# A change to a kernel

A Trainium2 kernel in Tile. Each change is traced through the code before it is run; then its result is given, and at the end why.

## The kernel

This version passes the check below.

~~~python
import math
from contextlib import ExitStack
import concourse.bass as bass
import concourse.tile as tile
from concourse import mybir
from concourse.bass import ds
from concourse.masks import make_identity
from concourse._compat import with_exitstack
F32 = mybir.dt.float32
I32 = mybir.dt.int32
I16 = mybir.dt.int16
BF16 = mybir.dt.bfloat16
U8 = mybir.dt.uint8
AF = mybir.ActivationFunctionType
OP = mybir.AluOpType
AX = mybir.AxisListType
ENG = mybir.EngineType
PSUM = bass.MemoryType.PSUM
P = 128
S = 64
V = 32
V3 = 3 * V
D = S + V3
TB = 5
BG = 25
EG = BG * TB * P
BT = 3
EB = BT * P
W = 16
Q = 4
KB = 4
SIDE = KB * BT
CT = 2 * SIDE
AHEAD = 3 * CT
NF = 4
OWN = 68
BATCH = 16
EVERY = 2
MARGIN = 128
NO = 16
NWT = 224
NPR = 2 * S + 3 * V3
ROWS = 4 * W
CYC = [(i, (i + 1) % 3, (i + 2) % 3) for i in range(3)]
PIECE = {k: n for n, k in enumerate(
    ("w2a", "w2b", "D0", "D1", "D2", "C0", "C1", "C2", "w1a", "w1b", "B0", "B1", "B2"))}
@with_exitstack
def gnn_kernel(
    ctx: ExitStack,
    tc: tile.TileContext,
    x,
    xs_t,
    xv_t,
    attr,
    src,
    dst,
    dst_b,
    ea,
    es_t,
    lin1_ws,
    lin1_wv,
    fc_w1,
    fc_w2,
    sc_ws,
    sc_wv,
    lin2_ws,
    lin2_wv,
    out,
):
    nc = tc.nc
    N = x.shape[0]
    NT = attr.shape[1]
    NP = NT * P
    G = src.shape[0]
    GT = src.shape[2]
    TT = G * GT
    NB = -(-TT // BT)
    RATE = round(N / NB)
    assert NP >= N - 1 + W
    consts = ctx.enter_context(tc.tile_pool(name="consts", bufs=1))
    dram = ctx.enter_context(tc.tile_pool(name="dram", bufs=1, space=bass.MemoryType.DRAM))
    h_tab = dram.tile([N, D], F32, name="h_tab")
    bounds = dram.tile([1, NB], I32, name="bounds")
    of_tile = dram.tile([1, NB * BT], I32, name="of_tile")
    least = dram.tile([1, 1], I32, name="least")
    in_order = ctx.enter_context(ExitStack())
    in_order.enter_context(tc.manual_schedule(
        engines={ENG.PE, ENG.DVE, ENG.Activation, ENG.Pool, ENG.SP}))
    rel = consts.tile([P, TT], I16, name="rel")
    rows = consts.tile([1, NB], I32, name="rows")
    early = consts.tile([1, 1], F32, name="early")
    zero = consts.tile([P, 1], F32, name="zero")
    nc.vector.memset(zero, 0.0)
    ones = consts.tile([1, P], F32, name="ones")
    nc.vector.memset(ones, 1.0)
    again = consts.tile([1, 1], I32, name="again")
    redo = consts.tile([1, 1], I32, name="redo")
    loads = ctx.enter_context(tc.tile_pool(name="loads", bufs=2))
    ends = ctx.enter_context(ExitStack())
    ends_pool = ends.enter_context(tc.tile_pool(name="ends", bufs=1))
    def quads(halves):
        out = []
        for t in range(0, max(halves), 2):
            out.append([(half, u) for u in range(t, t + 2) for half in range(2) if u < halves[half]])
        return out
    chunks = [(c, (SIDE, SIDE)) for c in range(0, TT - CT + 1, CT)]
    left = len(chunks) * CT
    if left < TT:
        assert BT <= TT - left < 2 * BT
        chunks.append((left, (BT, TT - left - BT)))
    def tile_of(c, half, u):
        t0, halves = chunks[c]
        return t0 + half * halves[0] + u
    steps = []
    for c, (_, halves) in enumerate(chunks):
        for i, slots in enumerate(quads(halves)):
            steps.append((c, i, [(tile_of(c, half, u), half, u) for half, u in slots]))
    slot_of = {}
    for _, _, tiles in steps:
        for t, _, _ in tiles:
            slot_of[t] = len(slot_of)
    aheads = {}
    def ahead(t):
        a0 = t // AHEAD * AHEAD
        if a0 not in aheads:
            n = min(AHEAD, TT - a0)
            idx = loads.tile([P, AHEAD], I32, name="idx")
            eat = loads.tile([P, AHEAD, 4], F32, name="eat")
            k = 0
            while k < n:
                g, u = divmod(a0 + k, GT)
                m = min(n - k, GT - u)
                nc.sync.dma_start(idx[:, k:k + m], src[g][:, u:u + m])
                nc.sync.dma_start(eat[:, k:k + m].rearrange("p t k -> p (t k)"),
                                  ea[g].rearrange("p t k -> p (t k)")[:, 4 * u:4 * (u + m)])
                k += m
            aheads[a0] = a0, idx, eat
        return aheads[a0]
    def index(t):
        a0, idx, _ = ahead(t)
        return idx[:, t - a0:t - a0 + 1]
    def by_slots(out, of, n, f):
        m = n // CT
        for u in range(SIDE if m else 0):
            o, i = out[:, 2 * u:2 * u + 1], of[:, u:u + 1]
            f(bass.AP(tensor=o.tensor, offset=o.offset,
                      ap=[o.ap[0], [CT * o.ap[1][0], m], [o.ap[1][0], 2], *o.ap[2:]]),
              bass.AP(tensor=i.tensor, offset=i.offset,
                      ap=[i.ap[0], [CT * i.ap[1][0], m], [SIDE * i.ap[1][0], 2], *i.ap[2:]]),
              u // BT, m)
        return m * CT
    def blocks_of(j):
        c, k = divmod(j, KB)
        n = -(-chunks[c][1][0] // BT)
        return 2 * KB * c + k, 2 * KB * c + n + k
    def in_pairs(a):
        return a.rearrange("o (c k h) -> o h c k", k=KB, h=2)
    ess = {}
    def load_chunk(c, queue=nc.sync):
        if c in ess:
            return
        t0, halves = chunks[c]
        es = ess[c] = loads.tile([2 * S, SIDE * P], F32, name="es")
        for half, n in enumerate(halves):
            to = es[half * S:(half + 1) * S]
            e0 = (t0 + half * halves[0]) * P
            queue.dma_start(to[:, :n * P], es_t[:, e0:e0 + n * P])
    ident = consts.tile([P, P], F32, name="ident")
    make_identity(nc, ident)
    iota_i = consts.tile([P, W], I32, name="iota_i")
    nc.gpsimd.iota(iota_i, pattern=[[1, W]], base=0, channel_multiplier=0)
    eps = consts.tile([P, 1], F32, name="eps")
    nc.vector.memset(eps, 1e-5)
    w1 = consts.tile([2 * S, 2 * S], F32, name="w1")
    nc.vector.memset(w1, 0.0)
    w2 = consts.tile([2 * S, 2, NWT], F32, name="w2")
    nc.vector.memset(w2, 0.0)
    l2 = consts.tile([P, 11, V3], F32, name="l2")
    nc.vector.memset(l2, 0.0)
    share = ends_pool.tile([1, NB], I32, name="share")
    even = NB // (2 * KB) * 2 * KB
    U = 4
    dt = ends_pool.tile([P, TT], I32, name="dt")
    base_f = ends_pool.tile([1, NB], F32, name="base_f")
    assert N % 4 == 0
    QN = N // 4
    CH = U * P
    starts = list(range(0, QN, CH))
    with tc.tile_pool(name="nodes", bufs=len(starts)) as nodes, tc.tile_pool(
        name="nodes_ps", bufs=6, space=PSUM
    ) as nps, tc.tile_pool(name="z_ps", bufs=2, space=PSUM) as zps:
        loaded = []
        def load(c0):
            cn = min(CH, QN - c0)
            xw = nodes.tile([P, 2, 2, CH], F32, name="xw")
            xz = nodes.tile([P, CH], F32, name="xz")
            for k, m in enumerate((xs_t, xv_t)):
                nc.sync.dma_start(xw[:, k, :, :cn],
                                  bass.AP(tensor=m.tensor, offset=m[0:1, c0:c0 + 1].offset,
                                          ap=[[2 * QN, P], [QN, 2], [1, cn]]))
            z = xv_t[2 * V:2 * V + 1, c0:c0 + 1]
            nc.sync.dma_start(xz[:, :cn], bass.AP(tensor=z.tensor, offset=z.offset,
                                                  ap=[[QN, P], [1, cn]]))
            loaded.append((c0, cn, xw, xz))
        load(starts[0])
        def spread(w, ap):
            return bass.AP(tensor=w.tensor, offset=w.offset, ap=[*ap, [1, w.shape[1]]])
        ws = ends_pool.tile([P, S], F32, name="ws")
        nc.scalar.dma_start(ws, spread(lin1_ws, [[S, S], [0, 2]]))
        wv = ends_pool.tile([P, V], F32, name="wv")
        for i in range(2):
            nc.scalar.dma_start(wv[i * S:(i + 1) * S], spread(lin1_wv, [[V, V], [0, 2]]))
        wz = ends_pool.tile([P, V], F32, name="wz")
        nc.scalar.dma_start(wz, spread(lin1_wv, [[V, V], [0, 4]]))
        NQ = -(-QN // P)
        at_q = ends_pool.tile([P, 4, NQ], F32, name="at_q")
        for q in range(4):
            t0, s = divmod(q * QN, P)
            nc.gpsimd.dma_start(at_q[:P - s, q], attr[s:, t0:t0 + NQ])
            if s:
                m = min(NQ, NT - t0 - 1)
                assert m == NQ or P - s >= QN - (NQ - 1) * P
                nc.gpsimd.dma_start(at_q[P - s:, q, :m], attr[:s, t0 + 1:t0 + 1 + m])
        nc.gpsimd.iota(share[:, :even], pattern=[[2 * KB * RATE, even // (2 * KB)], [RATE, KB], [KB * RATE, 2]],
                       base=0, channel_multiplier=0)
        nc.gpsimd.iota(share[:, even:], pattern=[[RATE, NB - even]], base=even * RATE, channel_multiplier=0)
        for c0 in starts[1:3]:
            load(c0)
        nc.scalar.dma_start(dt[0:1], dst[0:1])
        at = consts.tile([P, NT], F32, name="at")
        nc.scalar.dma_start(at, attr)
        for c0 in starts[3:]:
            load(c0)
        l1s = consts.tile([P, 2, S], F32, name="l1s")
        l1v = consts.tile([P, 2, 2, V], F32, name="l1v")
        l1z = consts.tile([P, 4, V], F32, name="l1z")
        halves = ends_pool.tile([P, 2], F32, name="halves")
        sides = ends_pool.tile([P, 2, 2], F32, name="sides")
        quarter = ends_pool.tile([P, 4], F32, name="quarter")
        nc.vector.tensor_reduce(halves, ident.rearrange("p (r h) -> p h r", h=2), AX.X, OP.add)
        nc.vector.tensor_scalar_mul(halves, halves, 1.0 / math.sqrt(S))
        nc.vector.tensor_mul(l1s, ws[:, None, :].to_broadcast([P, 2, S]),
                             halves[:, :, None].to_broadcast([P, 2, S]))
        nc.vector.tensor_reduce(sides, ident.rearrange("p (i r h) -> p h i r", i=2, h=2), AX.X, OP.add)
        nc.vector.tensor_scalar_mul(sides, sides, 1.0 / math.sqrt(V))
        nc.vector.tensor_mul(l1v, wv[:, None, None, :].to_broadcast([P, 2, 2, V]),
                             sides[:, :, :, None].to_broadcast([P, 2, 2, V]))
        nc.vector.tensor_reduce(quarter, ident.rearrange("p (c q) -> p q c", q=4), AX.X, OP.add)
        nc.vector.tensor_scalar_mul(quarter, quarter, 1.0 / math.sqrt(V))
        nc.vector.tensor_mul(l1z, wz[:, None, :].to_broadcast([P, 4, V]),
                             quarter[:, :, None].to_broadcast([P, 4, V]))
        scales = []
        def scale(most):
            for m, by in scales[:most]:
                nc.vector.tensor_scalar_mul(m, m, by)
            del scales[:most]
        def block_diagonal(name, w, n, scale, queue=nc.scalar):
            k = w.shape[0]
            m = consts.tile([n * k, n * k], F32, name=name)
            nc.vector.memset(m, 0.0)
            for i in range(n):
                queue.dma_start(m[i * k:(i + 1) * k, i * k:(i + 1) * k], w)
            if scale != 1.0:
                scales.append((m, scale))
            return m
        index(0)
        raw = ends_pool.tile([2 * S, NWT], F32, name="raw")
        for half in range(2):
            r = slice(half * S, (half + 1) * S)
            nc.sync.dma_start(w1[r, r], fc_w1)
            nc.sync.dma_start(raw[r], fc_w2)
        def bases():
            firsts = dt[0:1, 0:(even - 1) * BT + 1:BT].rearrange("o (c h k) -> o h c k", k=KB, h=2)
            for half in range(2):
                nc.vector.tensor_copy(in_pairs(rows[:, :even])[:, half], firsts[:, half])
            nc.vector.tensor_copy(rows[:, even:], dt[0:1, even * BT:(NB - 1) * BT + 1:BT])
            nc.vector.tensor_copy(base_f, rows)
            nc.vector.tensor_sub(share, rows, share)
            nc.vector.tensor_reduce(early, share, AX.X, OP.min)
            nc.vector.tensor_scalar(early, early, -float(MARGIN), None, op0=OP.is_lt)
        for c0, cn, xw, xz in loaded:
            if c0 == 3 * CH:
                bases()
            ht = nodes.tile([P, 4, U, D], F32, name="ht", bufs=3)
            pz = zps.tile([P, U, 4, V], F32, name="pz")
            b0 = c0 // P
            nb = -(-cn // P)
            for u in range(nb):
                c = slice(u * P, min(cn, (u + 1) * P))
                n = c.stop - c.start
                ps = nps.tile([P, 2, 2, 2, S], F32, name="hp")
                for s in range(2):
                    for k, m in enumerate((l1s.rearrange("p h c -> p (h c)"),
                                           l1v.rearrange("p h i c -> p (h i c)"))):
                        nc.tensor.matmul(ps[:n, :, s, k], xw[:, k, s, c], m, start=True, stop=True)
                nc.vector.tensor_mul(
                    ht[:n, :, u, :P], ps[:n].rearrange("p h s k c -> p (h s) (k c)"),
                    at_q[:n, :, b0 + u, None].to_broadcast([n, 4, P]))
                nc.tensor.matmul(pz[:n, u].rearrange("p q c -> p (q c)"), xz[:, c],
                                 l1z.rearrange("p q c -> p (q c)"), start=True, stop=True)
            n = min(cn, P)
            assert cn == nb * P or nb == 1
            nc.vector.tensor_mul(
                ht[:n, :, :nb, P:], pz[:n, :nb].rearrange("p u q c -> p q u c"),
                at_q[:n, :, b0:b0 + nb, None].to_broadcast([n, 4, nb, V]))
            for q in range(4):
                r0 = q * QN + c0
                (nc.sync if cn < CH else nc.gpsimd).dma_start(
                    h_tab[r0:r0 + cn, :].rearrange("(u p) d -> p u d", p=n), ht[:n, q, :nb])
    lo_ps = ends.enter_context(tc.tile_pool(name="lo_ps", bufs=1, space=PSUM))
    lo = lo_ps.tile([P, -(-NB // 512) * 512], F32, name="lo")
    for b0 in range(0, NB, 512):
        b1 = min(NB, b0 + 512)
        nc.tensor.matmul(lo[:, b0:b1], ones, base_f[:, b0:b1], start=True, stop=True)
    load_chunk(0, nc.gpsimd)
    nc.gpsimd.dma_start(dt, dst)
    half_at = consts.tile([P, NT], F32, name="half_at")
    nc.vector.tensor_scalar_mul(half_at, at, 0.5)
    iota = consts.tile([P, W], F32, name="iota")
    nc.vector.tensor_copy(iota, iota_i)
    for half in range(2):
        r = slice(half * S, (half + 1) * S)
        at_c = 0
        for a, b in ((64, 128), (0, 64), (192, 224), (160, 192), (128, 160)):
            nc.vector.tensor_scalar_mul(w2[r, half, at_c:at_c + b - a], raw[r, a:b], 1.0 / math.sqrt(64))
            at_c += b - a
    scs = consts.tile([S, V3], F32, name="scs")
    nc.sync.dma_start(scs, sc_ws)
    scv = block_diagonal("scv", sc_wv, 3, 1.0 / math.sqrt(V), nc.sync)
    al_s = 0.25 / math.sqrt(96)
    al_v = 0.25 / math.sqrt(128)
    maps = [("s", 0, ("w1a", "w1b"), lin2_ws, 0, 0, al_s)]
    maps += [("v", 0, (f"B{i}",), lin2_wv, S, i * V, al_v) for i in range(3)]
    for i, j, l in CYC:
        maps += [("s", 1 + i, (f"C{i}",), lin2_ws, S, 0, al_s / math.sqrt(3)),
                 ("v", 1 + i, ("w2a", "w2b"), lin2_wv, 0, i * V, al_v),
                 ("v", 1 + i, (f"D{j}",), lin2_wv, S + V, l * V, -al_v / math.sqrt(2)),
                 ("v", 1 + i, (f"D{l}",), lin2_wv, S + V, j * V, al_v / math.sqrt(2))]
    terms = {}
    for to, part, pieces, w, r0, c0, by in maps:
        for k, piece in enumerate(pieces):
            four, at_p = divmod(PIECE[piece], 4)
            if four == 3:
                at_p = 3 - (len(PIECE) - 1) % 4 + at_p
            m = terms.setdefault((to, part, four), len(terms))
            at_r = at_p * V
            r = l2[at_r:at_r + V, m, c0:c0 + w.shape[1]]
            nc.sync.dma_start(r, w[r0 + k * V:r0 + (k + 1) * V])
            scales.append((r, by))
    assert len(terms) == 11
    scales.append((scs, 1.0 / math.sqrt(S)))
    def relative(out, of, b0, m):
        l = lo[:, 2 * b0:2 * b0 + 1]
        nc.vector.tensor_tensor(
            out, of, bass.AP(tensor=l.tensor, offset=l.offset,
                             ap=[l.ap[0], [2 * KB * l.ap[1][0], m], [l.ap[1][0], 2]]), op=OP.subtract)
    for t in range(by_slots(rel, dt, TT, relative), TT):
        nc.vector.tensor_tensor(rel[:, slot_of[t]:slot_of[t] + 1], dt[:, t:t + 1],
                                lo[:, t // BT:t // BT + 1], op=OP.subtract)
    ends.close()
    sums = ctx.enter_context(tc.tile_pool(name="sums", bufs=1))
    acc = sums.tile([V3, 2, NP], F32, name="acc")
    ZP = 16
    assert NP % ZP == 0
    def clear(k):
        c = slice(k * (NP // ZP), (k + 1) * (NP // ZP))
        nc.scalar.copy(acc[:, :, c], zero[:V3, :, None].to_broadcast([V3, 2, NP // ZP]))
    class Banks:
        def __init__(self, pool, name, cols, bufs):
            self.tiles = [pool.tile([P, cols], F32, name=f"{name}{k}") for k in range(bufs)]
            self.next = 0
        def tile(self, shape, dtype, name, tag=None):
            t = self.tiles[self.next]
            self.next = (self.next + 1) % len(self.tiles)
            flat = t[:shape[0], :math.prod(shape[1:])]
            names = "abc"[:len(shape) - 1]
            return flat.rearrange(f"p ({' '.join(names)}) -> p {' '.join(names)}",
                                  **dict(zip(names[1:], shape[2:])))
    def hidden(pool, psum, es, halves, t0, n):
        ph = psum.tile([2 * S, Q * P], F32, name="ph", tag="misc")
        hid = pool.tile([2 * S, Q * P], F32, name="hid")
        ends = [max(0, min(n, m - t0)) for m in halves]
        assert ends[0] >= ends[1]
        for k, c0, c1 in ((2 * S, 0, ends[1]), (S, ends[1], ends[0])):
            if c1 > c0:
                c = slice(c0 * P, c1 * P)
                nc.tensor.matmul(ph[:k, c], w1[:k, :k], es[:k, t0 * P + c0 * P:t0 * P + c1 * P],
                                 start=True, stop=True)
                nc.scalar.activation(hid[:k, c], ph[:k, c], AF.Silu, scale=1.0 / math.sqrt(64))
        return hid
    def gather(pool, idx):
        hg = pool.tile([P, Q, D], F32, name="hg")
        for t, i in enumerate(idx):
            nc.gpsimd.indirect_dma_start(
                out=hg[:, t, :], out_offset=None, in_=h_tab,
                in_offset=bass.IndirectOffsetOnAxis(ap=i, axis=0))
        return hg
    own = [n for n in range(OWN + 8, len(steps) - 4, OWN) if len(steps[n][2]) == Q]
    by_bytes = h_tab.rearrange("n d -> (n d)").bitcast(U8)
    row_bytes = 4 * D
    def places(pool, n):
        at_bytes = pool.tile([Q, P], I32, name="at_bytes")
        for k, (t, _, _) in enumerate(steps[n][2]):
            g, u = divmod(t, GT)
            with nc.allow_non_contiguous_dma(reason="the indices of one tile"):
                nc.sync.dma_start(at_bytes[k:k + 1], src[g][:, u:u + 1].rearrange("p u -> u p"))
        return at_bytes
    def rows_of(pool, at_bytes):
        hq = pool.tile([P, Q, D], F32, name="hq", bufs=1)
        flat_hq = hq.rearrange("p t d -> p (t d)").bitcast(U8)
        def job(t, p0):
            _, values = nc.values_load_multi_w_load_instructions(
                at_bytes[t:t + 1, p0:p0 + BATCH], engines=[ENG.SP], min_val=0,
                max_val=(N - 1) * row_bytes,
                skip_runtime_bounds_check_because="every entry of src is the index of a node")
            for p, v in enumerate(values, p0):
                nc.sync.dma_start(flat_hq[p:p + 1, t * row_bytes:(t + 1) * row_bytes],
                                  by_bytes[ds(v, row_bytes)][None])
        return hq, [lambda t=t, p0=p0: job(t, p0) for t in range(Q) for p0 in range(0, P, BATCH)]
    def weights(psum, hid, slots):
        pw = psum.tile([P, Q, 256], F32, name="pw")
        n = len(slots)
        for t in range(0, n, 2):
            half, c = slots[t]
            m = min(2, n - t)
            assert half == 0 and all(slots[t + k] == (k, c) for k in range(m))
            nc.tensor.matmul(pw[:, t:t + m, :NWT], hid[:m * S, c * P:(c + 1) * P], w2[:m * S, :m],
                             start=True, stop=True)
        return pw
    def products(pool, pw, hg, n, between=None):
        pr = pool.tile([P, Q, NPR], F32, name="pr", bufs=3)
        full = pr[:, :n, PIECE["w2a"] * V:]
        two = bass.AP(tensor=full.tensor, offset=full.offset,
                      ap=[full.ap[0], full.ap[1], [(PIECE["w1a"] - PIECE["w2a"]) * V, 2], [1, S]])
        nc.vector.tensor_mul(
            two,
            pw[:, :n, :2 * S].rearrange("p t (k c) -> p t k c", k=2),
            hg[:, :n, None, :S].to_broadcast([P, n, 2, S]))
        if between:
            between.pop(0)()
        for k, first in enumerate(("D0", "C0", "B0")):
            first = PIECE[first] * V
            nc.vector.tensor_mul(
                pr[:, :n, first:first + V3].rearrange("p t (i c) -> p t i c", i=3),
                pw[:, :n, None, 2 * S + k * V:2 * S + (k + 1) * V].to_broadcast([P, n, 3, V]),
                hg[:, :n, S:].rearrange("p t (i c) -> p t i c", i=3))
            if between:
                between.pop(0)()
        return pr
    def select(pool, r, e):
        oh = pool.tile([P, W], F32, name="oh")
        nc.vector.tensor_tensor(oh, r.to_broadcast([P, W]), iota, op=OP.is_equal)
        sel = pool.tile([P, 1, 4, W], F32, name="sel1")
        nc.vector.tensor_mul(sel, oh[:, None, None, :].to_broadcast([P, 1, 4, W]),
                             e[:, None, :, None].to_broadcast([P, 1, 4, W]))
        return sel
    sorted_eat = {}
    def by_slot(t):
        a0, _, eat = ahead(t)
        if a0 not in sorted_eat:
            n = min(AHEAD, TT - a0)
            eas = loads.tile([P, AHEAD, 4], F32, name="eas")
            m = n // CT
            for u in range(0, SIDE if m else 0, 2):
                o, i = eas[:, 2 * u:2 * u + 1], eat[:, u:u + 1]
                nc.scalar.copy(
                    bass.AP(tensor=o.tensor, offset=o.offset,
                            ap=[o.ap[0], [4 * CT, m], [8, 2], [4, 2], [1, 4]]),
                    bass.AP(tensor=i.tensor, offset=i.offset,
                            ap=[i.ap[0], [4 * CT, m], [4, 2], [4 * SIDE, 2], [1, 4]]))
            m *= CT
            for k in range(m, n):
                o = slot_of[a0 + k] - a0
                nc.scalar.copy(eas[:, o], eat[:, k])
            sorted_eat[a0] = eas
        return sorted_eat[a0]
    def one_hot(tiles, pw):
        n = len(tiles)
        t0 = slot_of[tiles[0][0]]
        oh = pw[:, :n, NWT:NWT + W]
        nc.vector.tensor_tensor(oh, rel[:, t0:t0 + n, None].to_broadcast([P, n, W]),
                                iota[:, None, :].to_broadcast([P, n, W]), op=OP.is_equal)
        return oh
    def select_quad(pool, tiles, oh):
        n = len(tiles)
        u = slot_of[tiles[0][0]] % AHEAD
        sel = pool.tile([P, Q, 4, W], F32, name="sel", bufs=3)
        nc.vector.tensor_mul(
            sel[:, :n], oh[:, :, None, :].to_broadcast([P, n, 4, W]),
            by_slot(tiles[0][0])[:, u:u + n, :, None].to_broadcast([P, n, 4, W]))
        return sel
    def add_tile(pa, half, sel, t, pr, start, stop):
        nc.tensor.matmul(pa[half * ROWS:(half + 1) * ROWS, :NPR],
                         sel[:, t].rearrange("p k w -> p (k w)"), pr, start=start, stop=stop)
    def turned(psum, sa, tt, b, n):
        pt = psum.tile([P, 512], F32, name="pt", tag="misc")
        k = n * ROWS
        for four in range(4):
            c = min(four * P, NPR - P)
            nc.tensor.transpose(pt[:, four * P:four * P + k], sa[:k, c:c + P], ident[:k, :k])
        by = pt.rearrange("c (f b k n) -> c f k b n", f=4, b=2, k=4)
        nc.scalar.copy(tt[:, :6, b:b + n].rearrange("c (f k) b n -> c f k b n", f=2),
                       by[:, :2, 1:, :n])
        nc.scalar.copy(tt[:, 6:, b:b + n], by[:, 2:, 0, :n])
    def second(pool, psum, tt, nb):
        po = psum.tile([V3, 2, NO, W], F32, name="po", tag="misc")
        for k, to in enumerate("sv"):
            of = [key for key in terms if key[0] == to]
            for n, (_, part, four) in enumerate(of):
                assert part and four < 2 or not part and four >= 2
                r = slice(P - V if four == 3 else 0, P)
                a = tt[r, four * 3 + part - 1 if part else 4 + four]
                nc.tensor.matmul(po[:, k, :nb], l2[r, terms[to, part, four]], a[:, :nb],
                                 start=(n == 0), stop=(n == len(of) - 1))
        os = pool.tile([V3, 2, NO, W], F32, name="os", bufs=1)
        nc.scalar.copy(os[:, :, :nb], po[:, :, :nb])
        return os
    def add(base, os, b):
        window = acc[:, :, ds(base, W)]
        nc.vector.tensor_add(window, window, os[:, :, b])
    def finish(fin, psum, t0, nt, p, most=NF):
        whole = nt if p == P else nt - 1
        xt = fin.tile([P, most, D], F32, name="xt", bufs=2)
        held = []
        if whole < nt:
            nc.vector.memset(xt[:, whole], 0.0)
        parts = [(slice(t0 * P, (t0 + whole) * P), slice(0, whole), P)] if whole else []
        if whole < nt:
            parts.append((slice((t0 + whole) * P, (t0 + whole) * P + p), slice(whole, nt), p))
        for nodes_of, k, n in parts:
            nc.sync.dma_start(xt[:n, k], x[nodes_of, :].rearrange("(t p) d -> p t d", p=n))
        def turn(k):
            if not held:
                held.extend(fin.tile([P, most, *shape], F32, name=name) for name, shape in (
                    ("g", [V3]), ("y", [D]), ("st", [6]), ("mv", [2]), ("rs", [])))
            g, y = held[:2]
            c = (t0 + k) * P
            pp = psum.tile([P, 512], F32, name="pp", tag="misc")
            for m in range(2):
                nc.tensor.transpose(pp[:, m * V3:(m + 1) * V3], acc[:, m, c:c + P], ident[:V3, :V3])
            half = half_at[:, t0 + k:t0 + k + 1]
            nc.scalar.activation(g[:, k], pp[:, :V3], AF.Tanh, scale=half)
            pg = pp[:, 2 * V3:2 * V3 + D]
            def gate():
                nc.vector.scalar_tensor_tensor(pg[:, :S], g[:, k, :S], 1.0, pp[:, :S],
                                               op0=OP.add, op1=OP.mult)
                nc.vector.scalar_tensor_tensor(
                    pg[:, S:].rearrange("p (c i) -> p i c", i=3),
                    g[:, k, None, S:].to_broadcast([P, 3, V]), 1.0,
                    pp[:, V3:2 * V3].rearrange("p (i c) -> p i c", i=3),
                    op0=OP.add, op1=OP.mult)
                nc.vector.scalar_tensor_tensor(y[:, k], pg, half, xt[:, k],
                                               op0=OP.mult, op1=OP.add)
            return gate
        def moments():
            _, y, st, mv, _ = held
            for k in range(nt):
                nc.vector.bn_stats(st[:, k], y[:, k])
            for k in range(nt):
                nc.vector.bn_aggr(mv[:, k], st[:, k])
        def root():
            mv, rs = held[3:]
            nc.scalar.activation(rs[:, :nt], mv[:, :nt, 1], AF.Sqrt, bias=eps)
        def norm():
            _, y, _, mv, rs = held
            nc.vector.reciprocal(rs[:, :nt], rs[:, :nt])
            for k in range(nt):
                nc.vector.tensor_scalar(y[:, k], y[:, k], mv[:, k, 0:1], rs[:, k:k + 1],
                                        op0=OP.subtract, op1=OP.mult)
            for nodes_of, k, n in parts:
                nc.sync.dma_start(out[nodes_of, :].rearrange("(t p) d -> p t d", p=n), y[:n, k])
        return [lambda k=k: turn(k) for k in range(nt)] + [
            moments, root, norm]
    tiles_of_nodes = -(-N // P)
    LAST = NF
    jobs = [(t, min(NF, tiles_of_nodes - LAST - t), P)
            for t in range(0, tiles_of_nodes - LAST, NF)]
    last_job = (tiles_of_nodes - LAST, LAST, N - (tiles_of_nodes - 1) * P)
    with tc.tile_pool(
        name="fin", bufs=1
    ) as fin, tc.tile_pool(
        name="mine", bufs=2
    ) as mine, tc.tile_pool(
        name="late", bufs=2
    ) as late, tc.tile_pool(name="edge", bufs=2) as edge, tc.tile_pool(
        name="deep", bufs=4
    ) as deep, tc.tile_pool(name="banks", bufs=1, space=PSUM) as banks:
        pw_ps = Banks(banks, "pw", Q * 256, 2)
        pa_ps = Banks(banks, "pa", 512, 2)
        misc_ps = Banks(banks, "misc", 512, 2)
        hids = {}
        def farthest(pool):
            far = pool.tile([P, 2], F32, name="far", bufs=1)
            def of(k, op):
                nc.vector.tensor_reduce(far[:, k:k + 1], rel, AX.X, op)
            def both():
                nc.vector.tensor_scalar(far[:, 0:1], far[:, 0:1], -float(W - 1), None, op0=OP.add)
                nc.vector.tensor_scalar(far[:, 1:2], far[:, 1:2], -1.0, None, op0=OP.mult)
                nc.vector.tensor_tensor(far[:, 0:1], far[:, 0:1], far[:, 1:2], op=OP.max)
                pf = misc_ps.tile([1, P], F32, name="pf", tag="misc")
                nc.tensor.transpose(pf, far[:, 0:1], ident)
                out = pool.tile([1, 1], F32, name="out_of", bufs=1)
                nc.vector.tensor_reduce(out, pf, AX.X, OP.max)
                nc.vector.tensor_scalar(again, out, 0.0, float(G), op0=OP.is_gt, op1=OP.mult)
                nc.vector.tensor_scalar(out, out, 0.0, None, op0=OP.is_gt)
                nc.vector.tensor_tensor(redo, early, out, op=OP.max)
            return {20: lambda: of(0, OP.max), 22: lambda: of(1, OP.min), 24: both}
        def fetch(n):
            if n < len(steps):
                c, i, tiles = steps[n]
                if i == 0:
                    load_chunk(c)
                for t, _, _ in tiles:
                    ahead(t)
        at_of, hq_of, rows_due = {}, {}, []
        def fetch_rows(n):
            for m in own:
                if n == max(1, m - OWN - 6):
                    at_of[m] = places(mine, m)
                if n == m - OWN + 2:
                    nc.vector.tensor_scalar_mul(at_of[m], at_of[m], float(row_bytes))
                    hq_of[m], jobs = rows_of(mine, at_of[m])
                    rows_due.extend((m, job) for job in jobs)
            if n % EVERY == 0 and rows_due:
                rows_due.pop(0)[1]()
            assert all(m > n for m, _ in rows_due)
        def hide(n):
            if n >= len(steps):
                return
            c, i, _ = steps[n]
            if i % 2:
                return
            load_chunk(c)
            hids[c, i // 2] = hidden(edge, misc_ps, ess[c], chunks[c][1], 2 * i, 4)
        CHN = 500
        def self_connection(c0):
            cn = min(CHN, N - c0)
            xs = loads.tile([S, CHN], F32, name="xs2", bufs=1)
            nc.sync.dma_start(xs[:, :cn], xs_t[:, c0:c0 + cn])
            xv = loads.tile([V3, CHN], F32, name="xv2", bufs=1)
            nc.sync.dma_start(xv[:, :cn], xv_t[:, c0:c0 + cn])
            def part(k, w, t):
                p = misc_ps.tile([V3, CHN], F32, name="psc", tag="misc")
                nc.tensor.matmul(p[:, :cn], w, t[:, :cn], start=True, stop=True)
                return lambda: nc.vector.tensor_add(acc[:, k, c0:c0 + cn], acc[:, k, c0:c0 + cn],
                                                    p[:, :cn])
            return [lambda: part(0, scs, xs), lambda: part(1, scv, xv)]
        pas = {}
        tts = {}
        turns = []
        maps_due, turns_due, adds = [], [], []
        def due(queue, n):
            out = []
            while queue and queue[0][0] <= n:
                out.append(queue.pop(0)[1:])
            return out
        def close(j, n):
            sa = late.tile([P, NPR], F32, name="sa")
            nc.scalar.copy(sa, pas.pop(j)[:, :NPR])
            turns_due.append((n + 2, j, sa))
        def turn_blocks(n, j, sa):
            if not turns:
                tts[0] = late.tile([P, 8, NO, W], F32, name="tt", bufs=1)
            turned(misc_ps, sa, tts[0], len(turns), 2)
            turns.extend((2 * j, 2 * j + 1))
            if len(turns) == NO or NB - 2 * j - 2 in (28, 18, 8, 0):
                done = list(turns)
                turns.clear()
                maps_due.append((n + 1, done))
        def output(n, blocks):
            while adds:
                for a in add_up(adds[0][0]):
                    add(*a)
            os = second(late, misc_ps, tts[0], len(blocks))
            at_base = {}
            run = sorted(blocks)
            while run:
                m = 1
                while m < len(run) and run[m] == run[0] + m:
                    m += 1
                _, values = nc.values_load_multi_w_load_instructions(
                    rows[0:1, run[0]:run[0] + m], engines=[ENG.DVE], min_val=0, max_val=N - 1,
                    skip_runtime_bounds_check_because="every entry of dst is the index of a node")
                at_base.update(zip(run[:m], values))
                run = run[m:]
            adds.extend((n + 2, b, os, k, at_base[b]) for k, b in enumerate(blocks))
        assert NB % 2 == 0
        ended = set()
        def sum_up(n, tiles, pr, sel):
            for slot, (t, half, u) in sorted(enumerate(tiles), key=lambda k: (k[1][2], k[1][1])):
                k, m = divmod(u, BT)
                j = t // CT * KB + k
                b = blocks_of(j)[half]
                assert b == t // BT
                if j not in pas and m == 0:
                    pas[j] = pa_ps.tile([P, 512], F32, name="pa")
                stop = m == BT - 1 or t == TT - 1
                add_tile(pas[j], half, sel, slot, pr[:, slot], start=(m == 0), stop=stop)
                if stop:
                    ended.add(b)
                    if set(blocks_of(j)) <= ended:
                        close(j, n)
        def add_up(n):
            if not adds or adds[0][0] > n:
                return []
            _, b, os, k, base = adds.pop(0)
            waiting.discard(blocks_of(b // 2)[b % 2])
            return [(base, os, k)]
        waiting = set(range(NB))
        to_do = list(jobs)
        turning, doing = [], []
        def begin():
            if to_do and not turning and not doing:
                t, nt, p = to_do[0]
                end = (t + nt - 1) * P + p
                if not waiting or min(waiting) * RATE >= end + MARGIN:
                    job = finish(fin, misc_ps, *to_do.pop(0))
                    turning.extend(job[:nt])
                    doing.extend(job[nt:])
        with in_order:
            fetch(0)
            hide(0)
            waits = []
            pieces = list(range(0, N, CHN))
            products_due = []
            checks = farthest(late)
            for n, (c, i, tiles) in enumerate(steps):
                if 2 <= n < 2 + ZP // 2:
                    for k in range(2):
                        clear(2 * (n - 2) + k)
                if 1 <= n < 10:
                    scale(3)
                if n in checks:
                    checks[n]()
                fetch(n + 4)
                fetch_rows(n)
                hg = hq_of.pop(n) if n in own else gather(deep, [index(t) for t, _, _ in tiles])
                pw = weights(pw_ps, hids[c, i // 2], [(half, u - i // 2 * 4) for _, half, u in tiles])
                rest = turning.pop(0)() if turning else None
                step_on = not rest and doing.pop(0) if doing and not turning and not rest else None
                ready = []
                def first(n=n):
                    if rest:
                        rest()
                    ready.extend(add_up(n))
                oh = one_hot(tiles, pw)
                pr = products(edge, pw, hg, len(tiles), [first, lambda n=n: ready.extend(add_up(n))])
                sel = select_quad(edge, tiles, oh)
                for a in ready:
                    add(*a)
                if step_on:
                    step_on()
                begin()
                waits.append((tiles, pr, sel))
                while len(waits) > (2 if n + 4 < len(steps) else 1):
                    sum_up(n, *waits.pop(0))
                hide(n + 2)
                if n + 2 != len(steps):
                    for blocks, in due(maps_due, n):
                        output(n, blocks)
                    for j, sa in due(turns_due, n):
                        turn_blocks(n, j, sa)
                if products_due:
                    products_due.pop(0)()()
                if n % 30 == 13 and pieces:
                    products_due.extend([lambda: (lambda: None)] * 3 + self_connection(pieces.pop(0)))
            assert not pieces and not products_due and not scales
            nc.gpsimd.drain()
            last_steps = finish(fin, misc_ps, *last_job, most=LAST)
            n = len(steps)
            while waits:
                sum_up(n, *waits.pop(0))
            while turns_due or maps_due:
                n += 1
                for blocks, in due(maps_due, n):
                    output(n, blocks)
                for j, sa in due(turns_due, n):
                    turn_blocks(n, j, sa)
            assert len(adds) <= NO
            n += 2
            while adds:
                for a in add_up(n) + add_up(n):
                    add(*a)
            while turning or doing or to_do:
                begin()
                for f in turning:
                    f()()
                for f in doing:
                    f()
                turning.clear()
                doing.clear()
            for f in last_steps[:LAST]:
                f()()
            for f in last_steps[LAST:]:
                f()
        n_redo = nc.values_load(redo[0:1, 0:1], min_val=0, max_val=1)
        with tc.For_i(0, n_redo, 1):
            n_again = nc.values_load(again[0:1, 0:1], min_val=0, max_val=G)
            for half in range(2):
                nc.sync.dma_start(
                    bounds[:, :even].rearrange("o (c h k) -> o h c k", k=KB, h=2)[:, half],
                    in_pairs(rows[:, :even])[:, half])
            nc.sync.dma_start(bounds[:, even:], rows[:, even:])
            for t in range(BT):
                nc.sync.dma_start(of_tile[0].rearrange("(b t) -> b t", t=BT)[:, t:t + 1],
                                  bounds[0, :, None])
            with tc.For_i(0, n_again, 1) as g, tc.For_i(0, GT, 1) as k:
                t = g * GT + k
                idx = loads.tile([P, 1], I32, name="idx1", bufs=1)
                nc.sync.dma_start(idx, src[ds(g, 1), :, ds(k, 1)].rearrange("o p t -> p (o t)"))
                eat = loads.tile([P, 4], F32, name="eat1", bufs=1)
                nc.sync.dma_start(eat, ea[ds(g, 1), :, ds(k, 1)].rearrange("o p t k -> p (o t k)"))
                base0 = loads.tile([P, 1], I32, name="base1", bufs=1)
                nc.sync.dma_start(base0, of_tile[0:1, ds(t, 1)].to_broadcast([P, 1]))
                to = loads.tile([P, 1], I32, name="to1", bufs=1)
                nc.sync.dma_start(to, dst[:, ds(t, 1)])
                line = loads.tile([1, P], I32, name="line1", bufs=1)
                with nc.allow_non_contiguous_dma(reason="one tile's destinations"):
                    nc.sync.dma_start(line, dst[:, ds(t, 1)].rearrange("p o -> o p"))
                ends = loads.tile([1, 2], I32, name="ends1", bufs=1)
                for k, op in enumerate((OP.min, OP.max)):
                    nc.vector.tensor_reduce(ends[:, k:k + 1], line, AX.X, op)
                nc.sync.dma_start(least, ends[:, 0:1])
                low = loads.tile([P, 1], I32, name="low1", bufs=1)
                nc.sync.dma_start(low, least.to_broadcast([P, 1]))
                es = loads.tile([2 * S, SIDE * P], F32, name="es")
                nc.sync.dma_start(es[:S, :P], es_t[:, ds(t * P, P)])
                hid = hidden(edge, misc_ps, es, (1, 0), 0, 1)
                hg = gather(deep, [idx])
                pr = products(edge, weights(pw_ps, hid, [(0, 0)]), hg, 1)
                r = edge.tile([P, 1], F32, name="r", bufs=1)
                had = edge.tile([P, 2], F32, name="had", bufs=1)
                nc.vector.tensor_tensor(r, to, base0, op=OP.subtract)
                nc.vector.tensor_scalar(had[:, 0:1], r, 0.0, None, op0=OP.is_ge)
                nc.vector.tensor_scalar(had[:, 1:2], r, float(W), float(2 * NP), op0=OP.is_lt,
                                        op1=OP.mult)
                nc.vector.tensor_mul(had[:, 0:1], had[:, 0:1], had[:, 1:2])
                nc.vector.tensor_tensor(r, to, low, op=OP.subtract)
                nc.vector.tensor_add(r, r, had[:, 0:1])
                first = nc.values_load(ends[0:1, 0:1], min_val=0, max_val=N - 1)
                last = nc.values_load(ends[0:1, 1:2], min_val=0, max_val=N - 1)
                with tc.For_i(first, last + 1, W) as base:
                    base = nc.s_assert_within(
                        base, 0, N - 1, skip_runtime_bounds_check_because="it is at most `last`")
                    pa = pa_ps.tile([P, 512], F32, name="pa")
                    sel = select(late, r, eat)
                    add_tile(pa, 0, sel, 0, pr[:, 0], start=True, stop=True)
                    sa = late.tile([P, NPR], F32, name="sa")
                    nc.scalar.copy(sa[:ROWS], pa[:ROWS, :NPR])
                    tt = late.tile([P, 8, NO, W], F32, name="tt", bufs=1)
                    turned(misc_ps, sa, tt, 0, 1)
                    add(base, second(late, misc_ps, tt, 1), 0)
                    nc.vector.tensor_scalar_add(r, r, -float(W))
            for pool, job, most in [(fin, job, NF) for job in jobs] + [(fin, last_job, LAST)]:
                job_steps = finish(pool, misc_ps, *job, most=most)
                for f in job_steps[:job[1]]:
                    f()()
                for f in job_steps[job[1]:]:
                    f()
_WEIGHTS = ["lin1_ws", "lin1_wv", "fc_w1", "fc_w2", "sc_ws", "sc_wv", "lin2_ws", "lin2_wv"]
def kernel(**inputs):
    import numpy as _np
    import concourse.bacc as _bacc
    import concourse.tile as _tile
    from concourse import mybir as _mybir
    from concourse.bass_utils import run_bass_kernel_spmd as _run
    def given(name):
        return _np.asarray(inputs[name])
    x, src, dst = given("x"), given("src"), given("dst")
    n, e = x.shape[0], src.shape[0]
    nt = -(-(n - 1 + W) // P)
    attr = _np.zeros(nt * P, x.dtype)
    attr[:n] = given("node_vec1")[:, 0]
    tiles = BG * TB
    laid = {
        "x": x,
        "xs_t": x[:, :S].T,
        "xv_t": x[:, S:].reshape(n, V, 3).transpose(2, 1, 0).reshape(V3, n),
        "attr": attr.reshape(nt, P).T,
        "src": src.reshape(-1, tiles, P).transpose(0, 2, 1),
        "dst": dst.reshape(-1, P).T,
        "dst_b": dst.reshape(-1, EG),
        "ea": given("edge_attr_4").reshape(-1, tiles, P, 4).transpose(0, 2, 1, 3),
        "es_t": given("edge_attr_64").T,
        **{k: given(f"L0_gnn_{k}") for k in _WEIGHTS},
    }
    nc = _bacc.Bacc("TRN2", target_bir_lowering=False, num_devices=1)
    arrays, args = {}, []
    for name, a in laid.items():
        a = _np.ascontiguousarray(a)
        arrays[f"in_{name}_dram"] = a
        args.append(nc.dram_tensor(f"in_{name}_dram", a.shape, _mybir.dt.from_np(a.dtype),
                                   kind="ExternalInput").ap())
    args.append(nc.dram_tensor("out_0_dram", x.shape, F32, kind="ExternalOutput").ap())
    with _tile.TileContext(nc) as tc:
        gnn_kernel(tc, *args)
    r = _run(nc, [arrays], core_ids=[0])
    return r.results[0]["out_0_dram"]
~~~

## The check

Each version is built for the chip and then run in the instruction-level simulator with its race detector on. The run must end, and the outputs must be finite and agree with the reference within bounds. A version can fail by a data race, a semaphore race, a deadlock, NaN or inf, wrong values, a read of memory that it has not written, or a refusal by the build. The simulator fills memory that was never written with NaN and refuses most reads of bytes that still belong to an earlier tile. Tile gives a tile its slot at its first write; tiles of one tag take their slots in the order in which the code first writes them, while other ready work may be reordered; a deadlock over slots is found when the kernel is built. The race detector takes semaphore waits and drains, with what follows from them, as order. Queue order serves between TensorE's matmuls and transposes, except in the row-tile case below; on another engine it does not order a compute instruction's write after an earlier compute instruction's read, whatever the distance. It also counts as data races, when nothing orders them, two engines on one PSUM bank and 32-partition quadrant, reads included; two matmuls from different row tiles of one tiling mode into one bank and quadrant; and two Pool instructions in which different Q7 cores both read or both write the same 16 partitions, the cores being counted from each operand's start partition. A wait on an engine's compute instruction covers its earlier compute instructions. Most reads of SBUF or PSUM bytes last written under another tensor's name are refused, padding included.

## Change 1, to the kernel above

~~~diff
--- before.py
+++ after.py
@@ -186,6 +186,7 @@
     QN = N // 4
     CH = U * P
     starts = list(range(0, QN, CH))
+    starts = starts[-1:] + starts[:-1]
     with tc.tile_pool(name="nodes", bufs=len(starts)) as nodes, tc.tile_pool(
         name="nodes_ps", bufs=6, space=PSUM
     ) as nps, tc.tile_pool(name="z_ps", bufs=2, space=PSUM) as zps:
@@ -213,14 +214,15 @@
         wz = ends_pool.tile([P, V], F32, name="wz")
         nc.scalar.dma_start(wz, spread(lin1_wv, [[V, V], [0, 4]]))
         NQ = -(-QN // P)
-        at_q = ends_pool.tile([P, 4, NQ], F32, name="at_q")
+        at_q = ends_pool.tile([P, NQ, 4], F32, name="at_q")
+        at_k = ends_pool.tile([P, 4, NQ], F32, name="at_k")
         for q in range(4):
             t0, s = divmod(q * QN, P)
-            nc.gpsimd.dma_start(at_q[:P - s, q], attr[s:, t0:t0 + NQ])
+            nc.gpsimd.dma_start(at_k[:P - s, q], attr[s:, t0:t0 + NQ])
             if s:
                 m = min(NQ, NT - t0 - 1)
                 assert m == NQ or P - s >= QN - (NQ - 1) * P
-                nc.gpsimd.dma_start(at_q[P - s:, q, :m], attr[:s, t0 + 1:t0 + 1 + m])
+                nc.gpsimd.dma_start(at_k[P - s:, q, :m], attr[:s, t0 + 1:t0 + 1 + m])
         nc.gpsimd.iota(share[:, :even], pattern=[[2 * KB * RATE, even // (2 * KB)], [RATE, KB], [KB * RATE, 2]],
                        base=0, channel_multiplier=0)
         nc.gpsimd.iota(share[:, even:], pattern=[[RATE, NB - even]], base=even * RATE, channel_multiplier=0)
@@ -231,6 +233,7 @@
         nc.scalar.dma_start(at, attr)
         for c0 in starts[3:]:
             load(c0)
+        nc.vector.tensor_copy(at_q, at_k.rearrange("p q b -> p b q"))
         l1s = consts.tile([P, 2, S], F32, name="l1s")
         l1v = consts.tile([P, 2, 2, V], F32, name="l1v")
         l1z = consts.tile([P, 4, V], F32, name="l1z")
@@ -281,32 +284,34 @@
         for c0, cn, xw, xz in loaded:
             if c0 == 3 * CH:
                 bases()
-            ht = nodes.tile([P, 4, U, D], F32, name="ht", bufs=3)
+            ht = nodes.tile([P, U, 4, D], F32, name="ht", bufs=3)
             pz = zps.tile([P, U, 4, V], F32, name="pz")
             b0 = c0 // P
             nb = -(-cn // P)
-            for u in range(nb):
-                c = slice(u * P, min(cn, (u + 1) * P))
-                n = c.stop - c.start
+            blocks = [slice(u * P, min(cn, (u + 1) * P)) for u in range(nb)]
+            n = min(cn, P)
+            assert all(c.stop - c.start == n for c in blocks)
+            for u, c in enumerate(blocks):
+                nc.tensor.matmul(pz[:n, u].rearrange("p q c -> p (q c)"), xz[:, c],
+                                 l1z.rearrange("p q c -> p (q c)"), start=True, stop=True)
+            nc.vector.tensor_mul(
+                ht[:n, :nb, :, P:], pz[:n, :nb],
+                at_q[:n, b0:b0 + nb, :, None].to_broadcast([n, nb, 4, V]))
+            for u, c in enumerate(blocks):
                 ps = nps.tile([P, 2, 2, 2, S], F32, name="hp")
                 for s in range(2):
                     for k, m in enumerate((l1s.rearrange("p h c -> p (h c)"),
                                            l1v.rearrange("p h i c -> p (h i c)"))):
                         nc.tensor.matmul(ps[:n, :, s, k], xw[:, k, s, c], m, start=True, stop=True)
                 nc.vector.tensor_mul(
-                    ht[:n, :, u, :P], ps[:n].rearrange("p h s k c -> p (h s) (k c)"),
-                    at_q[:n, :, b0 + u, None].to_broadcast([n, 4, P]))
-                nc.tensor.matmul(pz[:n, u].rearrange("p q c -> p (q c)"), xz[:, c],
-                                 l1z.rearrange("p q c -> p (q c)"), start=True, stop=True)
-            n = min(cn, P)
-            assert cn == nb * P or nb == 1
-            nc.vector.tensor_mul(
-                ht[:n, :, :nb, P:], pz[:n, :nb].rearrange("p u q c -> p q u c"),
-                at_q[:n, :, b0:b0 + nb, None].to_broadcast([n, 4, nb, V]))
-            for q in range(4):
-                r0 = q * QN + c0
-                (nc.sync if cn < CH else nc.gpsimd).dma_start(
-                    h_tab[r0:r0 + cn, :].rearrange("(u p) d -> p u d", p=n), ht[:n, q, :nb])
+                    ht[:n, u, :, :P], ps[:n].rearrange("p h s k c -> p (h s) (k c)"),
+                    at_q[:n, b0 + u, :, None].to_broadcast([n, 4, P]))
+                to = h_tab.rearrange("(q r) d -> r q d", q=4)[c0 + u * P:c0 + u * P + n]
+                if n == P:
+                    nc.gpsimd.dma_start(to, ht[:, u])
+                else:
+                    for q in range(4):
+                        nc.gpsimd.dma_start(to[:, q], ht[:n, u, q])
     lo_ps = ends.enter_context(tc.tile_pool(name="lo_ps", bufs=1, space=PSUM))
     lo = lo_ps.tile([P, -(-NB // 512) * 512], F32, name="lo")
     for b0 in range(0, NB, 512):
~~~

### Trace

1. The hunks in order.
 - `starts = starts[-1:] + starts[:-1]`: chunk order rotates; touches the `load` calls, `loaded`, and the moment of `bases()`.
 - `at_q` becomes `[P, NQ, 4]`; a new `at_k` `[P, 4, NQ]` in `ends_pool` takes the Pool-queue DMAs from `attr`.
 - `nc.vector.tensor_copy(at_q, at_k.rearrange("p q b -> p b q"))`: a new DVE instruction over both whole tiles.
 - `ht` becomes `[P, U, 4, D]`; the `blocks` list and its assert; the `pz` matmuls and their multiply move ahead of the `hp` matmuls.
 - The stores to `h_tab` become one per block, all on the Pool queue, with a `(q r) d -> r q d` view; a short block stores per quarter.

2. Sizes, as far as the printed lines fix them. GT = BG*TB = 125, so TT = 125·G. `assert BT <= TT - left < 2 * BT` needs TT mod 24 in {0, 3, 4, 5}, and `assert NB % 2 == 0` needs an even ceil(TT/3). G = 20, 24 and 25 satisfy both. The old assertion `cn == nb * P or nb == 1` requires QN mod 512 to be at most 128 or a multiple of 128. `assert not pieces` caps N by the steps: G = 25 gives 130·6 + 2 = 782 steps and 26 pieces, hence N ≤ 13000. W = 16 per 384 edges needs well over 24 edges a node on average. With 400000 edges, degree 32 gives N = 12500, QN = 3125, and 3125 − 6·512 = 53, which fits every assertion. N = 10000 does not (2500 mod 512 = 452). N is inferred, as setup_inputs itself is left out; N = 12500 is used below.

3. Rotation. `starts` = 3072, 0, 512, 1024, 1536, 2048, 2560. Is every chunk loaded once? `load(starts[0])`, `starts[1:3]`, `starts[3:]` cover seven, and `xw`, `xz` have `bufs=len(starts)` = 7 slots. `bases()` runs at c0 = 1536, the fifth trip; its `dt[0:1]` load is issued on the Activation queue before, and `base_f` is read by PE only after the loop. Closed by those lines.

4. Writers of `at_k`. NQ = ceil(3125/128) = 25; NT = ceil(12515/128) = 98.
 - q = 0: t0 = 0, s = 0; all 128 partitions, 25 columns.
 - q = 1: 3125 = 24·128 + 53; partitions 0–74 from `attr[53:, 24:49]`, then m = min(25, 73) = 25 on 75–127. Complete.
 - q = 2: 6250 = 48·128 + 106; partitions 0–21, then m = min(25, 49) = 25 on 22–127. Complete.
 - q = 3: 9375 = 73·128 + 31; partitions 0–96 from `attr[31:, 73:98]`, 25 columns. Then m = min(25, 98 − 73 − 1) = 24, so `at_k[P - s:, q, :m]` writes columns 0–23 only on partitions 97–127.
 Thus `at_k[97:128, 3, 24]`, 31 elements, has no writer. No memset covers the tile.

5. Did those holes matter before? The old readers of block 24 used n = 53 rows: `at_q[:n, :, b0 + u, None]`. Rows 97–127 of that column were never touched. The assertion `P - s >= QN - (NQ - 1) * P` is 97 ≥ 53: it protects exactly that narrowed read and permits the hole.

6. Does the new copy stay narrow? `nc.vector.tensor_copy(at_q, at_k.rearrange("p q b -> p b q"))` names all 128 partitions, all 25 blocks and all 4 quarters. At b = 24, q = 3 it reads partitions 97–127, whose bytes nobody wrote under the name `at_k`. The copy is unconditional and stands before the loop. Its order against the Pool-queue DMAs is tracked by Tile, but no wait can produce bytes that have no writer.

7. Does the finding rest on N alone? With QN = 128a + r, m < NQ when ceil((4r+15)/128) − floor(3r/128) < 2, for example r ≤ 28 or 43–60. For r such as 106 or for whole blocks, the hole vanishes. The presence of `min(NQ, NT - t0 - 1)` and of the escape `m == NQ or ...` fits a drawn size with a short m, and r = 53 is one. The residual doubt is the unseen N.

8. Would the hole reach an output? `at_q[97:128, 24, 3]` is read by none of the later multiplies, which take `[:n]` with n = 53 for b = 24. So neither `h_tab` nor `out` would carry the NaN; the read in the copy is itself the violation.

9. `pz` before `hp`. `pz` is 4·4·32 = 512 fp32, one 2 KiB bank; `hp` is 2·2·2·64 = 512, one bank; 2 + 6 bufs = 8 banks. Could a later `start=True` in the `pz` bank hurt an earlier block? The Trainium skill's PSUM page says such a matmul clears bits and not data, and each block here is a single matmul with nothing to accumulate. DVE reads `pz` only after the four matmuls. PE issues `pz` then `hp` in each trip and DVE consumes in that same order, so no slot cycle arises.

10. `ht` and the operands. First trip c0 = 3072: b0 = 24, cn = 53, nb = 1, n = 53; it writes `ht[:53, 0, :, 128:]` and `ht[:53, 0, :, :128]`, all 160 columns. A full trip has nb = 4, n = 128. `at_q[:n, b0:b0+nb, :, None]` broadcasts to `[n, nb, 4, 32]`, the same shape as `pz[:n, :nb]`. One PSUM input and one SBUF input per multiply, fp32, so the one-PSUM-tensor limit of that page is kept.

11. Stores. Row q·QN + c0 + u·128 + p, column d, meets `ht[p, u, q, d]`: `to` is `[128, 4, 160]` and matches. The partition is dim 0 on the SBUF side. The short block stores `to[:, q]` of 53 rows from `ht[:53, 0, q]`, fully written. Coverage: 6·512 + 53 = 3125 rows in each quarter. Gathers read `h_tab` behind Tile's DRAM dependence on these writes. Closed.

12. Weighing. Rotation, PSUM reorder, layout and stores close. The whole-tile copy of `at_k` meets 31 unwritten elements whenever the last quarter is short, which the inferred N = 12500 makes certain on every schedule and ahead of any table write. The forecast is a refusal for reading never-written memory; a report of NaN on the way is the nearest alternative.

Verdict before the run: it reads memory that it has not written, or goes out of bounds (chance of passing: 14 in 100).

### Result

The version read memory that it had not written, or went out of bounds.

~~~text
RuntimeError: Attempt to read data for sbuf tensor at_k_121 (id: 28) accessed memory that's partially uninitialized
~~~

## Trying a fix

Steps 4 and 6 found this fault: tensor `at_k_121` is the `at_k` whose `at_k[97:128, 3, 24]` has no writer, and the whole-tile `tensor_copy` into `at_q` reads it. The repair is to copy only the rows that the multiplies use, which step 5's assertion covers.

~~~diff
--- before.py
+++ after.py
@@ -234,5 +234,7 @@
         for c0 in starts[3:]:
             load(c0)
-        nc.vector.tensor_copy(at_q, at_k.rearrange("p q b -> p b q"))
+        short = QN - (NQ - 1) * P
+        nc.vector.tensor_copy(at_q[:, :NQ - 1], at_k[:, :, :NQ - 1].rearrange("p q b -> p b q"))
+        nc.vector.tensor_copy(at_q[:short, NQ - 1], at_k[:short, :, NQ - 1])
         l1s = consts.tile([P, 2, S], F32, name="l1s")
         l1v = consts.tile([P, 2, 2, V], F32, name="l1v")
~~~

With the inferred N = 12500, `short` is 53: the first copy reads columns 0 to 23, written on all partitions, and the second reads rows 0 to 52 of column 24, below the hole at 97. The multiplies read exactly what these copies write. No tile or space is added. The remaining risk is a second fault in the rotated chunks or the per-block stores that the early stop hid; steps 9 to 11 make that less likely. Chance of passing: 88 in 100.

The patched version passed the check.

The run confirms that the narrowed copies end the read of unwritten elements, and that no fault in the rotated chunks or per-block stores hid behind it; the patched version was not run on a chip. The patch cures the fault: it gives up no part of the change, at the price of one more DVE instruction. The cause states `at_k[97:128, 3, 24]` flatly, and like 53 it rests on the inferred N = 12500; the pass does not settle N.

## Why change 1 failed

The rule that decides the case comes from the check and the message: a `tensor_copy` that reads memory that was never written fails, whether or not a later line uses the value.

In the passing kernel the same hole stood in `at_q`, but the multiplies read it only through `[:n]`, and `P - s >= QN - (NQ - 1) * P` keeps those rows written.

On a chip the copy would move stale bytes into elements no later line reads, by the code; only the checker objects. Not run on a chip.

The trace in hindsight. The forecast was right. Steps 4 and 6 decided it. Step 7's "r ≤ 28" has to be read with r > 0, as its own "for whole blocks, the hole vanishes" says: where QN is a whole number of blocks, s = 0 for every quarter, so nothing is left unwritten. The figures 97, 24 and 31 rest on N = 12500, inferred in step 2 because setup_inputs is left out. The result settles that some part of `at_k` was unwritten, not that N. The rotation, PSUM order and stores of steps 3 and 9 to 11 stand also in the patched version, which passed.

To carry over. When a whole-tile copy replaces narrowed reads, check that every element of its source has a writer, since a short last DMA may have left a hole that the old slices never touched.
